# A change to a kernel

A Trainium2 kernel in raw Bass. Each change is traced through the code before it is run; then its result is given, and at the end why.

## The inputs

The reference program's inputs, by name, type and shape:

~~~text
x: float32 [2, 512, 128]
ctx_768: float32 [2, 32, 96]
L0_xattn_Wq: float32 [128, 128]
L0_xattn_bq: float32 [128]
L0_xattn_Wk: float32 [128, 96]
L0_xattn_bk: float32 [128]
L0_xattn_Wv: float32 [128, 96]
L0_xattn_bv: float32 [128]
L0_xattn_Wo: float32 [128, 128]
L0_xattn_bo: float32 [128]
L0_ffn_norm_scale: float32 [128]
L0_ffn_wg: float32 [128, 16]
L0_ffn_bg: float32 [16]
L0_ffn_w1: float32 [16, 128, 256]
L0_ffn_b1: float32 [16, 256]
L0_ffn_w2: float32 [16, 128, 128]
L0_ffn_b2: float32 [16, 128]
~~~

## The kernel

This version passes the check below.

~~~python
import concourse.bass as bass
from concourse import mybir
from contextlib import ExitStack
FP32 = mybir.dt.float32
FP32R = mybir.dt.float32r
BF16 = mybir.dt.bfloat16
U32 = mybir.dt.uint32
ALU = mybir.AluOpType
ACT = mybir.ActivationFunctionType
AX = mybir.AxisListType
B = 2
T = 4
P = 128
N = T * P
D = 128
C = 96
KV = 32
H = 16
HD = D // H
G = 4
HG = H // G
VW = HD + 1
E = 16
I = 128
K = 4
TOP = 8
SCALE = 1.0 / float(HD) ** 0.5
EPS = 1e-5
LIMIT = 7.0
ALPHA = 1.702
GELU_AT_LIMIT = LIMIT / (1.0 + 2.718281828459045 ** (-ALPHA * LIMIT))
PACK = {}
_at = 0
for _name, _n in (("wqT", D), ("woT", D), ("ident", P), ("wg", E), ("head_mask", H), ("group_mask", HG),
                  ("iota", E), ("bq", 1), ("norm_scale", 1)):
    PACK[_name] = (_at, _at + _n)
    _at += _n
PACK_COLS = _at
CTX = {"wkT": (0, D), "wvT": (D, 2 * D), "ctxT": (2 * D, 2 * D + B * KV)}
CTX_COLS = 2 * D + B * KV
W1 = 2 * I
Q = 4
QUADS = E // Q
def build(nc, x, pack, ctx, rows, b2, w1, w2, b1, out):
    gate_rows = nc.dram_tensor("gate_rows", (E, B, N), FP32).ap()
    st = ExitStack()
    with st:
        def sb(name, shape, dt=FP32):
            return st.enter_context(nc.sbuf_tensor(name, shape, dt))
        def sem(name):
            return st.enter_context(nc.semaphore(name))
        x_sb = sb("x_sb", [P, B, T, D])
        pk = sb("pk", [P, PACK_COLS])
        cx = sb("cx", [C + 1, CTX_COLS])
        row_sb = sb("row_sb", [P, D + E])
        b2_sb = sb("b2_sb", [E, D])
        w1_sb = sb("w1_sb", [D, E * W1])
        b1_sb = sb("b1_sb", [I, 2 * E])
        b1p = sb("b1p", [I, E])
        def par(name):
            return pk[:, PACK[name][0]:PACK[name][1]]
        def cpar(name):
            return cx[:, CTX[name][0]:CTX[name][1]]
        ident = par("ident")
        half = sb("half", [P, T])
        ctx4 = sb("ctx4", [C + 1, B, G, KV])
        KT = sb("KT", [D, B, KV])
        KBD = sb("KBD", [D, B, H, KV])
        VBD = sb("VBD", [P, B, G, HG, VW])
        xb = sb("xb", [P, B, T, D])
        stats = sb("stats", [P, B, T, 6])
        mv = sb("mv", [P, B, T, 2])
        ve = sb("ve", [P, B, T])
        rstd = sb("rstd", [P, B, T])
        xl = sb("xl", [P, B, T, D])
        xlT = sb("xlT", [D, B, N])
        qT = sb("qT", [D, B, N])
        mx = sb("mx", [P, B, T, H])
        sd = sb("sd", [P, B, T, H * KV])
        pr = sb("pr", [P, B, T, H * KV])
        pT = sb("pT", [P, B, T, G * P])
        rs = sb("rs", [P, B, T, H])
        on = sb("on", [P, B, T, D])
        oT = sb("oT", [D, B, N])
        x1 = sb("x1", [P, B, T, D])
        stats2 = sb("stats2", [P, B, T, 6])
        mv2 = sb("mv2", [P, B, T, 2])
        v2a = sb("v2a", [P, B, T])
        v2b = sb("v2b", [P, B, T])
        r12 = sb("r12", [P, B, T])
        r1 = sb("r1", [P, B, T])
        r1p = sb("r1p", [P, B, T])
        mr = sb("mr", [P, B, T])
        nmr = sb("nmr", [P, B, T])
        xn = sb("xn", [P, B, T, D])
        base = sb("base", [P, B, T, D])
        baseT = sb("baseT", [D, B, N])
        xh = sb("xh", [D, B, N], FP32R)
        xlo = sb("xlo", [D, B, N], FP32R)
        wgh = sb("wgh", [D, E], FP32R)
        wgl = sb("wgl", [D, E], FP32R)
        lg = sb("lg", [P, B, T, E])
        top = sb("top", [P, B, T, TOP])
        idx = sb("idx", [P, B, T, TOP], U32)
        idf = sb("idf", [P, B, T, K])
        td = sb("td", [P, B, T, K])
        te = sb("te", [P, B, T, K])
        ts = sb("ts", [P, B, T])
        tr = sb("tr", [P, B, T])
        gk = sb("gk", [P, B, T, K])
        oh = sb("oh", [P, B, T * K, E])
        og = sb("og", [P, B, T * K, E])
        gate = sb("gate", [P, B, T, E])
        gT = sb("gT", [E, B, N])
        w1h = [sb(f"w1h{s}", [D, W1], FP32R) for s in range(Q)]
        w1l = [sb(f"w1l{s}", [D, W1], FP32R) for s in range(Q)]
        w2s = [sb(f"w2s{s}", [I, D]) for s in range(Q)]
        gates_sb = [[sb(f"gates{b}{s}", [P, N]) for s in range(Q)] for b in range(B)]
        NS = 4
        ge = [sb(f"ge{s}", [I, N]) for s in range(NS)]
        bt = [sb(f"bt{s}", [I, N]) for s in range(NS)]
        pg = [sb(f"pg{s}", [I, N]) for s in range(NS)]
        sg = [sb(f"sg{s}", [I, N]) for s in range(NS)]
        o_sb = sb("o_sb", [D, B, N])
        warm = sb("warm", [P, N], BF16)
        bank = [st.enter_context(nc.psum_tensor(f"bank{i}", [P, N], FP32)) for i in range(8)]
        XT, QW = bank[0], bank[1]
        SC = bank[2:6]
        PT = bank[6:8]
        XNT = [bank[2], bank[6]]
        BST = [bank[3], bank[7]]
        LGP = [bank[4], bank[6]]
        GTP = [bank[5], bank[7]]
        ACC = bank[0:2]
        HB = bank[2:4]
        HA = bank[4:6]
        pk_in = sem("pk_in")
        x_in = [sem(f"x_in{b}") for b in range(B)]
        ctx_in = sem("ctx_in")
        rows_in = sem("rows_in")
        b1_in = sem("b1_in")
        b2_in = sem("b2_in")
        w1_in = [sem(f"w1_in{q}") for q in range(QUADS)]
        w2_in = [sem(f"w2_in{s}") for s in range(Q)]
        gates_in = [[sem(f"gates_in{b}{s}") for s in range(Q)] for b in range(B)]
        half_set = sem("half_set"); warm_set = sem("warm_set")
        ctx4_made = sem("ctx4_made"); kv_psum = sem("kv_psum"); kt_made = sem("kt_made")
        kbd_made = sem("kbd_made"); vbd_made = sem("vbd_made"); xb_made = sem("xb_made")
        stats_made = sem("stats_made"); mv_made = sem("mv_made"); ve_made = sem("ve_made")
        rstd_made = sem("rstd_made"); xl_made = sem("xl_made"); xlT_psum = sem("xlT_psum")
        xlT_made = sem("xlT_made"); q_psum = sem("q_psum"); q_made = sem("q_made")
        scores_psum = sem("scores_psum"); mx_made = sem("mx_made"); sd_made = sem("sd_made")
        pr_made = sem("pr_made"); pT_psum = sem("pT_psum"); pT_made = sem("pT_made"); pv_psum = sem("pv_psum")
        rs_made = sem("rs_made"); on_made = sem("on_made"); oT_psum = sem("oT_psum"); oT_made = sem("oT_made")
        wo_psum = sem("wo_psum"); x1_made = sem("x1_made"); stats2_made = sem("stats2_made")
        mv2_made = sem("mv2_made"); v2a_made = sem("v2a_made"); v2b_made = sem("v2b_made")
        r12_made = sem("r12_made"); r1_made = sem("r1_made"); mr_made = sem("mr_made"); nmr_made = sem("nmr_made")
        xn_made = sem("xn_made"); base_made = sem("base_made"); xnT_psum = sem("xnT_psum")
        baseT_psum = sem("baseT_psum"); baseT_made = sem("baseT_made")
        wgh_made = sem("wgh_made"); wgl_made = sem("wgl_made"); xh_made = sem("xh_made"); xlo_made = sem("xlo_made")
        lg_psum = sem("lg_psum"); lg_made = sem("lg_made"); top_made = sem("top_made"); idx_made = sem("idx_made")
        idf_made = sem("idf_made"); td_made = sem("td_made"); te_made = sem("te_made"); ts_made = sem("ts_made")
        tr_made = sem("tr_made"); gk_made = sem("gk_made"); oh_made = sem("oh_made"); og_made = sem("og_made")
        gate_made = sem("gate_made"); gT_psum = sem("gT_psum"); gT_made = sem("gT_made")
        gates_out = [sem(f"gates_out{b}") for b in range(B)]
        b1p_made = sem("b1p_made")
        first_w1h = sem("first_w1h"); first_w1l = sem("first_w1l")
        w1h_made = sem("w1h_made"); w1l_made = sem("w1l_made")
        hb_psum = sem("hb_psum"); ha_psum = sem("ha_psum")
        ge_made = sem("ge_made"); bt_made = sem("bt_made"); pg_made = sem("pg_made"); sg_made = sem("sg_made")
        down_done = sem("down_done"); o_made = sem("o_made")
        out_done = [sem(f"out_done{b}") for b in range(B)]
        def raw_w1(e):
            return w1_sb[:, bass.ds(e * W1, W1)]
        block = st.enter_context(nc.Block())
        @block.sync
        def _(sp):
            sp.dma_start(x_sb[:, 0], x[0].rearrange("(p t) c -> p t c", t=T)).then_inc(x_in[0], 16)
            sp.dma_start(x_sb[:, 1], x[1].rearrange("(p t) c -> p t c", t=T)).then_inc(x_in[1], 16)
            sp.dma_start(row_sb[:, 0:D], rows[0:D].partition_broadcast(P)).then_inc(rows_in, 16)
            sp.dma_start(row_sb[:, D:D + E], rows[D:D + E].partition_broadcast(P)).then_inc(rows_in, 16)
            for q in range(QUADS):
                sp.dma_start(w1_sb[:, q * Q * W1:(q + 1) * Q * W1],
                             w1[:, q * Q * W1:(q + 1) * Q * W1]).then_inc(w1_in[q], 16)
                if q == 0:
                    for s in range(Q):
                        sp.dma_start(w2s[s][:], w2[s]).then_inc(w2_in[s], 16)
                    sp.dma_start(b1_sb[:], b1).then_inc(b1_in, 16)
                    sp.dma_start(b2_sb[:], b2).then_inc(b2_in, 16)
            for b in range(B):
                sp.wait_ge(gT_made, b + 1)
                sp.dma_start(gate_rows[:, b], gT[:, b]).then_inc(gates_out[b], 16)
                sp.wait_ge(gates_out[b], 16)
                for s in range(Q):
                    sp.dma_start(gates_sb[b][s][:], gate_rows[s, b].partition_broadcast(P)
                                 ).then_inc(gates_in[b][s], 16)
            with sp.Fori(0, QUADS - 1) as q:
                for b in range(B):
                    for s in range(Q):
                        sp.wait_ge(pg_made, q * (B * Q) + (b * Q + s + 1))
                        sp.dma_start(gates_sb[b][s][:],
                                     gate_rows[bass.ds(q * Q + (Q + s), 1), b].partition_broadcast(P)
                                     ).then_inc(gates_in[b][s], 16)
                        if b == B - 1:
                            sp.wait_ge(down_done, q * (B * Q) + (b * Q + s + 1))
                            sp.dma_start(w2s[s][:], w2[bass.ds(q * Q + (Q + s), 1)].rearrange("a i d -> (a i) d")
                                         ).then_inc(w2_in[s], 16)
            for b in range(B):
                sp.wait_ge(o_made, b + 1)
                sp.dma_start(out[:, b], o_sb[:, b]).then_inc(out_done[b], 16)
            for b in range(B):
                sp.wait_ge(out_done[b], 16)
        @block.gpsimd
        def _(pool):
            nc.gpsimd.memset(half[:], -0.5).then_inc(half_set, 1)
            pool.wait_ge(half_set, 1)
            for b in range(B):
                pool.wait_ge(ve_made, b + 1)
                nc.gpsimd.tensor_tensor(rstd[:, b], ve[:, b], half[:], ALU.pow).then_inc(rstd_made, 1)
            pool.wait_ge(rows_in, 32)
            for b in range(B):
                pool.wait_ge(x_in[b], 16)
                nc.gpsimd.tensor_tensor(xb[:, b], x_sb[:, b],
                                        row_sb[:, 0:D].unsqueeze(1).to_broadcast([P, T, D]),
                                        ALU.add).then_inc(xb_made, 1)
            pool.wait_ge(pk_in, 16)
            nc.gpsimd.tensor_copy(wgh[:], par("wg")).then_inc(wgh_made, 1)
            pool.wait_ge(wgh_made, 1)
            nc.gpsimd.tensor_tensor(wgl[:], par("wg"), wgh[:].bitcast(FP32), ALU.subtract).then_inc(wgl_made, 1)
            pool.wait_ge(w1_in[0], 16)
            for s in range(Q):
                nc.gpsimd.tensor_copy(w1h[s][:], raw_w1(s)).then_inc(first_w1h, 1)
                pool.wait_ge(first_w1h, s + 1)
                nc.gpsimd.tensor_tensor(w1l[s][:], raw_w1(s), w1h[s][:].bitcast(FP32),
                                        ALU.subtract).then_inc(first_w1l, 1)
            pool.wait_ge(b1_in, 16)
            nc.gpsimd.tensor_scalar(b1p[:], b1_sb[:, E:2 * E], 1.0, None, ALU.add).then_inc(b1p_made, 1)
            for b in range(B):
                pool.wait_ge(v2b_made, b + 1)
                nc.gpsimd.tensor_tensor(r12[:, b], v2b[:, b], half[:], ALU.pow).then_inc(r12_made, 1)
                pool.wait_ge(v2a_made, b + 1)
                nc.gpsimd.tensor_tensor(r1[:, b], v2a[:, b], half[:], ALU.pow).then_inc(r1_made, 1)
                pool.wait_ge(r1_made, b + 1)
                nc.gpsimd.tensor_tensor(mr[:, b], mv2[:, b, :, 0], r1[:, b], ALU.mult).then_inc(mr_made, 1)
                nc.gpsimd.tensor_scalar(r1p[:, b], r1[:, b], 1.0, None, ALU.add).then_inc(nmr_made, 1)
                pool.wait_ge(mr_made, b + 1)
                nc.gpsimd.tensor_scalar(nmr[:, b], mr[:, b], -1.0, None, ALU.mult).then_inc(nmr_made, 1)
        @block.vector
        def _(dve):
            def moments(b):
                dve.wait_ge(x_in[b], 16)
                for t in range(T):
                    nc.vector.bn_stats(stats[:, b, t], x_sb[:, b, t]).then_inc(stats_made, 1)
                for t in range(T):
                    dve.wait_ge(stats_made, b * T + t + 1)
                    nc.vector.bn_aggr(mv[:, b, t], stats[:, b, t]).then_inc(mv_made, 1)
                dve.wait_ge(mv_made, T * (b + 1))
                nc.vector.tensor_scalar(ve[:, b], mv[:, b, :, 1], EPS, None, ALU.add).then_inc(ve_made, 1)
            def normalise(b):
                dve.wait_ge(rstd_made, b + 1)
                for t in range(T):
                    nc.vector.tensor_scalar(xl[:, b, t], x_sb[:, b, t], mv[:, b, t, 0:1], rstd[:, b, t:t + 1],
                                            ALU.subtract, ALU.mult).then_inc(xl_made, 1)
            def maximum(n):
                dve.wait_ge(scores_psum, n + 1)
                nc.vector.tensor_reduce(mx[:, n // T, n % T], SC[n % T][:].rearrange("p (h k) -> p h k", h=H),
                                        AX.X, ALU.max).then_inc(mx_made, 1)
            def less_maximum(n):
                dve.wait_ge(mx_made, n + 1)
                nc.vector.tensor_tensor(sd[:, n // T, n % T].rearrange("p (h k) -> p h k", h=H),
                                        SC[n % T][:].rearrange("p (h k) -> p h k", h=H),
                                        mx[:, n // T, n % T].unsqueeze(2).to_broadcast([P, H, KV]),
                                        ALU.subtract).then_inc(sd_made, 1)
            def one_over_sum(n):
                dve.wait_ge(pv_psum, n + 1)
                nc.vector.reciprocal(rs[:, n // T, n % T],
                                     PT[n % 2][:, 0:H * VW].rearrange("p (h d) -> p h d", h=H)[:, :, HD]
                                     ).then_inc(rs_made, 1)
            def divide(n):
                dve.wait_ge(rs_made, n + 1)
                nc.vector.tensor_tensor(on[:, n // T, n % T].rearrange("p (h d) -> p h d", h=H),
                                        PT[n % 2][:, 0:H * VW].rearrange("p (h d) -> p h d", h=H)[:, :, 0:HD],
                                        rs[:, n // T, n % T].unsqueeze(2).to_broadcast([P, H, HD]),
                                        ALU.mult).then_inc(on_made, 1)
            def residual(b):
                dve.wait_ge(wo_psum, b + 1)
                dve.wait_ge(xb_made, b + 1)
                nc.vector.tensor_tensor(x1[:, b], QW[:].rearrange("p (t c) -> p t c", t=T), xb[:, b],
                                        ALU.add).then_inc(x1_made, 1)
                dve.wait_ge(x1_made, b + 1)
                for t in range(T):
                    nc.vector.bn_stats(stats2[:, b, t], x1[:, b, t]).then_inc(stats2_made, 1)
                for t in range(T):
                    dve.wait_ge(stats2_made, b * T + t + 1)
                    nc.vector.bn_aggr(mv2[:, b, t], stats2[:, b, t]).then_inc(mv2_made, 1)
                dve.wait_ge(mv2_made, T * (b + 1))
                nc.vector.tensor_scalar(v2b[:, b], mv2[:, b, :, 1], 1.0 + EPS, EPS * EPS, ALU.mult,
                                        ALU.add).then_inc(v2b_made, 1)
                nc.vector.tensor_scalar(v2a[:, b], mv2[:, b, :, 1], EPS, None, ALU.add).then_inc(v2a_made, 1)
            def renormalise(b):
                dve.wait_ge(r12_made, b + 1)
                for t in range(T):
                    nc.vector.tensor_scalar(xn[:, b, t], x1[:, b, t], mv2[:, b, t, 0:1], r12[:, b, t:t + 1],
                                            ALU.subtract, ALU.mult).then_inc(xn_made, 1)
            def low_part(b):
                dve.wait_ge(xh_made, b + 1)
                nc.vector.scalar_tensor_tensor(xlo[:, b], XNT[b][:], par("norm_scale"), xh[:, b].bitcast(FP32),
                                               ALU.mult, ALU.subtract).then_inc(xlo_made, 1)
            def choose(b):
                dve.wait_ge(lg_psum, b + 1)
                nc.vector.tensor_tensor(lg[:, b], LGP[b][:, 0:T * E].rearrange("p (t e) -> p t e", t=T),
                                        row_sb[:, D:D + E].unsqueeze(1).to_broadcast([P, T, E]),
                                        ALU.add).then_inc(lg_made, 1)
                dve.wait_ge(lg_made, b + 1)
                for t in range(T):
                    nc.vector.max(top[:, b, t], lg[:, b, t]).then_inc(top_made, 1)
                dve.wait_ge(top_made, T * (b + 1))
                nc.vector.tensor_tensor(td[:, b], top[:, b, :, 0:K], top[:, b, :, 0:1].to_broadcast([P, T, K]),
                                        ALU.subtract).then_inc(td_made, 1)
                for t in range(T):
                    nc.vector.max_index(idx[:, b, t], top[:, b, t], lg[:, b, t]).then_inc(idx_made, 1)
                dve.wait_ge(idx_made, T * (b + 1))
                nc.vector.tensor_copy(idf[:, b], idx[:, b, :, 0:K]).then_inc(idf_made, 1)
                dve.wait_ge(te_made, b + 1)
                nc.vector.tensor_reduce(ts[:, b], te[:, b], AX.X, ALU.add).then_inc(ts_made, 1)
            def weigh(b):
                dve.wait_ge(idf_made, b + 1)
                nc.vector.tensor_tensor(oh[:, b], par("iota").unsqueeze(1).to_broadcast([P, T * K, E]),
                                        idf[:, b].rearrange("p t k -> p (t k)").unsqueeze(2)
                                        .to_broadcast([P, T * K, E]), ALU.is_equal).then_inc(oh_made, 1)
                dve.wait_ge(ts_made, b + 1)
                nc.vector.reciprocal(tr[:, b], ts[:, b]).then_inc(tr_made, 1)
                dve.wait_ge(tr_made, b + 1)
                nc.vector.tensor_tensor(gk[:, b], te[:, b], tr[:, b].unsqueeze(2).to_broadcast([P, T, K]),
                                        ALU.mult).then_inc(gk_made, 1)
                dve.wait_ge(gk_made, b + 1)
                dve.wait_ge(oh_made, b + 1)
                nc.vector.tensor_tensor(og[:, b], oh[:, b],
                                        gk[:, b].rearrange("p t k -> p (t k)").unsqueeze(2)
                                        .to_broadcast([P, T * K, E]), ALU.mult).then_inc(og_made, 1)
                dve.wait_ge(og_made, b + 1)
                nc.vector.tensor_reduce(gate[:, b], og[:, b].rearrange("p (t k) e -> p t e k", t=T),
                                        AX.X, ALU.add).then_inc(gate_made, 1)
            def upper(n, j, e):
                dve.wait_ge(hb_psum, n + 1)
                nc.vector.tensor_scalar(bt[j % NS][:], HB[j % 2][:], b1p[:, bass.ds(e, 1)], LIMIT + 1.0,
                                        ALU.add, ALU.min).then_inc(bt_made, 1)
            def gated(n, j, q):
                dve.wait_ge(bt_made, n + 1)
                dve.wait_ge(gates_in[j // Q][j % Q], q * 16 + 16)
                nc.vector.scalar_tensor_tensor(pg[j % NS][:], bt[j % NS][:], 1.0 - LIMIT, gates_sb[j // Q][j % Q][:],
                                               ALU.max, ALU.mult).then_inc(pg_made, 1)
            def product(n, j):
                dve.wait_ge(ge_made, n + 1)
                dve.wait_ge(pg_made, n + 1)
                nc.vector.scalar_tensor_tensor(sg[j % NS][:], ge[j % NS][:], GELU_AT_LIMIT, pg[j % NS][:],
                                               ALU.min, ALU.mult).then_inc(sg_made, 1)
            nc.vector.memset(warm[:], 0.0).then_inc(warm_set, 1)
            moments(0)
            dve.wait_ge(ctx_in, 16)
            nc.vector.tensor_copy(ctx4[:], cpar("ctxT").rearrange("c (b k) -> c b k", b=B).unsqueeze(2)
                                  .to_broadcast([C + 1, B, G, KV])).then_inc(ctx4_made, 1)
            normalise(0)
            moments(1)
            dve.wait_ge(kv_psum, 1)
            nc.vector.tensor_copy(KT[:], PT[0][:, 0:B * KV].rearrange("p (b k) -> p b k", b=B)).then_inc(kt_made, 1)
            dve.wait_ge(kt_made, 1)
            dve.wait_ge(pk_in, 16)
            for b in range(B):
                nc.vector.tensor_tensor(KBD[:, b], KT[:, b].unsqueeze(1).to_broadcast([D, H, KV]),
                                        par("head_mask").unsqueeze(2).to_broadcast([D, H, KV]),
                                        ALU.mult).then_inc(kbd_made, 1)
            normalise(1)
            dve.wait_ge(kv_psum, 2)
            for b in range(B):
                for g in range(G):
                    nc.vector.tensor_tensor(
                        VBD[:, b, g, :, 0:HD],
                        PT[1][:, b * D + g * 32:b * D + g * 32 + 32].rearrange("p (j d) -> p j d", d=HD),
                        par("group_mask").unsqueeze(2).to_broadcast([P, HG, HD]), ALU.mult).then_inc(vbd_made, 1)
                nc.vector.tensor_copy(VBD[:, b, :, :, HD], par("group_mask").unsqueeze(1)
                                      .to_broadcast([P, G, HG])).then_inc(vbd_made, 1)
            for n in range(B * T + 3):
                if n >= 3:
                    one_over_sum(n - 3)
                if n < B * T:
                    maximum(n)
                if n >= 3:
                    divide(n - 3)
                if 1 <= n <= B * T:
                    less_maximum(n - 1)
                if n == B * T:
                    residual(0)
            dve.wait_ge(rows_in, 32)
            renormalise(0)
            residual(1)
            low_part(0)
            choose(0)
            renormalise(1)
            weigh(0)
            dve.wait_ge(b1p_made, 1)
            upper(0, 0, 0)
            low_part(1)
            gated(0, 0, 0)
            upper(1, 1, 1)
            choose(1)
            product(0, 0)
            gated(1, 1, 0)
            weigh(1)
            for j in (2, 3):
                upper(j, j, j)
                product(j - 1, j - 1)
                gated(j, j, 0)
            def step(q, k):
                n, j = q * (B * Q) + (Q + k), (Q + k) % (B * Q)
                later = k // Q
                upper(n, j, q * Q + (Q * later + j % Q))
                product(n - 1, (j - 1) % (B * Q))
                gated(n, j, q + later)
            with dve.Fori(0, QUADS - 1) as q:
                for k in range(B * Q):
                    step(q, k)
                    if 1 <= k <= Q:
                        s = k - 1
                        dve.wait_ge(w1h_made, q * Q + (s + 1))
                        nc.vector.tensor_tensor(w1l[s][:], raw_w1(q * Q + (Q + s)), w1h[s][:].bitcast(FP32),
                                                ALU.subtract).then_inc(w1l_made, 1)
            for k in range(Q):
                step(QUADS - 1, k)
            product(B * E - 1, B * Q - 1)
            for b in range(B):
                dve.wait_ge(down_done, B * E - Q * (B - 1 - b))
                dve.wait_ge(baseT_made, b + 1)
                nc.vector.tensor_tensor(o_sb[:, b], ACC[b][:], baseT[:, b], ALU.add).then_inc(o_made, 1)
        @block.scalar
        def _(act):
            act.dma_start(cx[:], ctx).then_inc(ctx_in, 16)
            act.dma_start(pk[:], pack).then_inc(pk_in, 16)
            nc.scalar.preload_act_table(ACT.Exp)
            def query(b):
                act.wait_ge(xlT_psum, b + 1)
                nc.scalar.copy(xlT[:, b], XT[:]).then_inc(xlT_made, 1)
                act.wait_ge(q_psum, b + 1)
                nc.scalar.activation(qT[:, b], QW[:], ACT.Identity, bias=par("bq")).then_inc(q_made, 1)
            def exponential(n):
                act.wait_ge(sd_made, n + 1)
                nc.scalar.activation(pr[:, n // T, n % T], sd[:, n // T, n % T], ACT.Exp,
                                     scale=SCALE).then_inc(pr_made, 1)
            def out_of_psum(n):
                act.wait_ge(pT_psum, n + 1)
                nc.scalar.copy(pT[:, n // T, n % T], PT[n % 2][:]).then_inc(pT_made, 1)
            def output(b):
                act.wait_ge(oT_psum, b + 1)
                nc.scalar.copy(oT[:, b], XT[:]).then_inc(oT_made, 1)
            def bases(b):
                act.wait_ge(nmr_made, 2 * (b + 1))
                for t in range(T):
                    nc.scalar.activation(base[:, b, t], x1[:, b, t], ACT.Identity, bias=nmr[:, b, t:t + 1],
                                         scale=r1p[:, b, t:t + 1]).then_inc(base_made, 1)
            def high_part(b):
                act.wait_ge(xnT_psum, b + 1)
                nc.scalar.activation(xh[:, b], XNT[b][:], ACT.Copy, scale=par("norm_scale")).then_inc(xh_made, 1)
            def base_out(b):
                act.wait_ge(baseT_psum, b + 1)
                nc.scalar.copy(baseT[:, b], BST[b][:]).then_inc(baseT_made, 1)
            def choice(b):
                act.wait_ge(td_made, b + 1)
                nc.scalar.activation(te[:, b], td[:, b], ACT.Exp).then_inc(te_made, 1)
            def gates(b):
                act.wait_ge(gT_psum, b + 1)
                nc.scalar.copy(gT[:, b], GTP[b][0:E, :]).then_inc(gT_made, 1)
            def activate(n, j, e):
                act.wait_ge(ha_psum, n + 1)
                nc.scalar.activation(ge[j % NS][:], HA[j % 2][:], ACT.Gelu_apprx_sigmoid,
                                     bias=b1_sb[:, bass.ds(e, 1)]).then_inc(ge_made, 1)
            act.wait_ge(pk_in, 16)
            query(0)
            query(1)
            for n in range(B * T + 1):
                if n < B * T:
                    exponential(n)
                if n:
                    out_of_psum(n - 1)
                if n == B * T - 1:
                    output(0)
            output(1)
            high_part(0)
            bases(0)
            choice(0)
            base_out(0)
            high_part(1)
            gates(0)
            act.wait_ge(b1_in, 16)
            activate(0, 0, 0)
            choice(1)
            bases(1)
            base_out(1)
            gates(1)
            for j in range(1, Q):
                activate(j, j, j)
            def step(q, k):
                n, j = q * (B * Q) + (Q + k), (Q + k) % (B * Q)
                activate(n, j, q * Q + (Q * (k // Q) + j % Q))
            for q in range(1, QUADS):
                act.wait_ge(w1_in[q], 16)
            with act.Fori(0, QUADS - 1) as q:
                for k in range(B * Q):
                    step(q, k)
                    if k < Q:
                        nc.scalar.copy(w1h[k][:], raw_w1(q * Q + (Q + k))).then_inc(w1h_made, 1)
            for k in range(Q):
                step(QUADS - 1, k)
        @block.tensor
        def _(pe):
            def warm_up(count):
                for _ in range(count):
                    nc.tensor.matmul(SC[0][:], warm[:, 0:P], warm[:], start=True, stop=True)
            def project(b):
                for t in range(T):
                    pe.wait_ge(xl_made, b * T + t + 1)
                    if b and t == 0:
                        pe.wait_ge(xlT_made, b)
                    last = nc.tensor.transpose(XT[:, t * P:(t + 1) * P], xl[:, b, t], ident)
                last.then_inc(xlT_psum, 1)
            def queries(b):
                pe.wait_ge(xlT_made, b + 1)
                if b:
                    pe.wait_ge(q_made, b)
                nc.tensor.matmul(QW[:], par("wqT"), xlT[:, b], start=True, stop=True).then_inc(q_psum, 1)
            def scores(n):
                b, t = n // T, n % T
                if t == 0:
                    pe.wait_ge(q_made, b + 1)
                    pe.wait_ge(kbd_made, b + 1)
                if b:
                    pe.wait_ge(sd_made, n - T + 1)
                nc.tensor.matmul(SC[t][:], qT[:, b, t * P:(t + 1) * P], KBD[:, b].rearrange("p h k -> p (h k)"),
                                 start=True, stop=True).then_inc(scores_psum, 1)
            def transpose_probs(n):
                pe.wait_ge(pr_made, n + 1)
                if n >= 2:
                    pe.wait_ge(on_made, n - 1)
                for g in range(G):
                    last = nc.tensor.transpose(PT[n % 2][:, g * P:(g + 1) * P],
                                               pr[:, n // T, n % T, g * P:(g + 1) * P], ident)
                last.then_inc(pT_psum, 1)
            def values(n):
                pe.wait_ge(pT_made, n + 1)
                for g in range(G):
                    last = nc.tensor.matmul(PT[n % 2][:, g * HG * VW:(g + 1) * HG * VW],
                                            pT[:, n // T, n % T, g * P:(g + 1) * P],
                                            VBD[:, n // T, g].rearrange("p j d -> p (j d)"), start=True, stop=True)
                last.then_inc(pv_psum, 1)
            def transpose_output(b):
                for t in range(T):
                    pe.wait_ge(on_made, b * T + t + 1)
                    last = nc.tensor.transpose(XT[:, t * P:(t + 1) * P], on[:, b, t], ident)
                last.then_inc(oT_psum, 1)
            def combine(b):
                pe.wait_ge(oT_made, b + 1)
                if b:
                    pe.wait_ge(x1_made, b)
                for t in range(T):
                    last = nc.tensor.matmul(QW[:, t * P:(t + 1) * P], oT[:, b, t * P:(t + 1) * P], par("woT"),
                                            start=True, stop=True)
                last.then_inc(wo_psum, 1)
            def transpose_xn(b):
                for t in range(T):
                    pe.wait_ge(xn_made, b * T + t + 1)
                    last = nc.tensor.transpose(XNT[b][:, t * P:(t + 1) * P], xn[:, b, t], ident)
                last.then_inc(xnT_psum, 1)
            def transpose_base(b):
                pe.wait_ge(base_made, T * (b + 1))
                for t in range(T):
                    last = nc.tensor.transpose(BST[b][:, t * P:(t + 1) * P], base[:, b, t], ident)
                last.then_inc(baseT_psum, 1)
            def logits(b):
                pe.wait_ge(xh_made, b + 1)
                pe.wait_ge(xlo_made, b + 1)
                pe.wait_ge(wgl_made, 1)
                for t in range(T):
                    o, c = LGP[b][:, t * E:(t + 1) * E], slice(t * P, (t + 1) * P)
                    nc.tensor.matmul(o, xh[:, b, c], wgh[:], start=True, stop=False)
                    nc.tensor.matmul(o, xlo[:, b, c], wgh[:], start=False, stop=False)
                    last = nc.tensor.matmul(o, xh[:, b, c], wgl[:], start=False, stop=True)
                last.then_inc(lg_psum, 1)
            def transpose_gates(b):
                pe.wait_ge(gate_made, b + 1)
                if b:
                    pe.wait_ge(baseT_made, b + 1)
                for t in range(T):
                    last = nc.tensor.transpose(GTP[b][0:E, t * P:(t + 1) * P], gate[:, b, t], ident)
                last.then_inc(gT_psum, 1)
            def bias_term(b):
                pe.wait_ge(gT_made, b + 1)
                pe.wait_ge(b2_in, 16)
                nc.tensor.matmul(ACC[b][:], b2_sb[:], gT[:, b], start=True, stop=False, skip_group_check=True)
            def up(n, j):
                s, b = j % Q, j // Q
                for cols, dst, done, read in ((slice(I, 2 * I), HB[j % 2], hb_psum, bt_made),
                                              (slice(0, I), HA[j % 2], ha_psum, ge_made)):
                    if not isinstance(n, int) or n >= 2:
                        pe.wait_ge(read, n - 1)
                    nc.tensor.matmul(dst[:], w1h[s][:, cols], xh[:, b], start=True, stop=False)
                    nc.tensor.matmul(dst[:], w1h[s][:, cols], xlo[:, b], start=False, stop=False)
                    nc.tensor.matmul(dst[:], w1l[s][:, cols], xh[:, b], start=False, stop=True).then_inc(done, 1)
            def down(n, j, q, last=False):
                s, b = j % Q, j // Q
                pe.wait_ge(sg_made, n + 1)
                if b == 0:
                    pe.wait_ge(w2_in[s], q * 16 + 16)
                nc.tensor.matmul(ACC[b][:], w2s[s][:], sg[j % NS][:], start=False, stop=last,
                                 skip_group_check=True).then_inc(down_done, 1)
            pe.wait_ge(warm_set, 1)
            warm_up(5)
            pe.wait_ge(ctx_in, 16)
            pe.wait_ge(ctx4_made, 1)
            nc.tensor.matmul(PT[0][:, 0:B * KV], cpar("wkT"), cpar("ctxT"), start=True, stop=True).then_inc(kv_psum, 1)
            for b in range(B):
                last = nc.tensor.matmul(PT[1][:, b * D:(b + 1) * D], ctx4[:, b].rearrange("c g k -> c (g k)"),
                                        cpar("wvT"), start=True, stop=True)
            last.then_inc(kv_psum, 1)
            pe.wait_ge(pk_in, 16)
            project(0)
            queries(0)
            project(1)
            scores(0)
            scores(1)
            queries(1)
            pe.wait_ge(vbd_made, (G + 1) * B)
            for n in range(B * T + 1):
                if n < B * T:
                    transpose_probs(n)
                if n + 2 < B * T:
                    scores(n + 2)
                if n:
                    values(n - 1)
                if n == B * T - 2:
                    transpose_output(0)
                if n == B * T - 1:
                    combine(0)
            transpose_output(1)
            transpose_xn(0)
            combine(1)
            logits(0)
            transpose_base(0)
            transpose_xn(1)
            pe.wait_ge(lg_made, 1)
            pe.wait_ge(first_w1l, Q)
            pe.wait_ge(baseT_made, 1)
            transpose_gates(0)
            up(0, 0)
            logits(1)
            pe.wait_ge(x1_made, 2)
            bias_term(0)
            pe.wait_ge(gT_made, 1)
            up(1, 1)
            transpose_base(1)
            down(0, 0, 0)
            up(2, 2)
            transpose_gates(1)
            down(1, 1, 0)
            up(3, 3)
            bias_term(1)
            def step(q, k):
                n, j = q * (B * Q) + (Q + k), (Q + k) % (B * Q)
                if k >= Q:
                    pe.wait_ge(w1l_made, q * Q + (k - Q + 1))
                up(n, j)
                down(n - 2, (j - 2) % (B * Q), q + (1 if k - 2 >= Q else 0))
            with pe.Fori(0, QUADS - 1) as q:
                for k in range(B * Q):
                    step(q, k)
            for k in range(Q):
                step(QUADS - 1, k)
            for n in (B * E - 2, B * E - 1):
                down(n, n % (B * Q), QUADS - 1, last=True)
def kernel(x, ctx_768, L0_xattn_Wq, L0_xattn_bq, L0_xattn_Wk, L0_xattn_bk, L0_xattn_Wv, L0_xattn_bv,
           L0_xattn_Wo, L0_xattn_bo, L0_ffn_norm_scale, L0_ffn_wg, L0_ffn_bg, L0_ffn_w1, L0_ffn_b1,
           L0_ffn_w2, L0_ffn_b2):
    import numpy as np
    import concourse.bacc as bacc
    from concourse.bass_utils import run_bass_kernel_spmd
    a = [np.asarray(v) for v in (x, ctx_768, L0_xattn_Wq, L0_xattn_bq, L0_xattn_Wk, L0_xattn_bk, L0_xattn_Wv,
                                 L0_xattn_bv, L0_xattn_Wo, L0_xattn_bo, L0_ffn_norm_scale, L0_ffn_wg, L0_ffn_bg,
                                 L0_ffn_w1, L0_ffn_b1, L0_ffn_w2, L0_ffn_b2)]
    x, ctx, wq, bq, wk, bk, wv, bv, wo, bo, ns, wg, bg, w1, b1, w2, b2 = a
    f = np.float32
    p = np.arange(P)
    ident = np.eye(P, dtype=f)
    head_mask = (p[:, None] // HD == np.arange(H)[None]).astype(f)
    group_mask = (p[:, None] // KV == np.arange(HG)[None]).astype(f)
    iota = np.broadcast_to(np.arange(E, dtype=f), (P, E))
    pack = np.concatenate([wq.T, wo.T, ident, wg, head_mask, group_mask, iota, bq[:, None], ns[:, None]], axis=1)
    ctx_pack = np.concatenate([
        np.concatenate([wk.T, bk[None]], axis=0),
        np.concatenate([wv.T, bv[None]], axis=0),
        np.concatenate([ctx.reshape(B * KV, C).T, np.ones((1, B * KV), f)], axis=0)], axis=1)
    w1s = w1.reshape(E, D, I, 2).transpose(1, 0, 3, 2).reshape(D, E * W1)
    b1s = b1.reshape(E, I, 2).transpose(1, 2, 0).reshape(I, 2 * E)
    rows = np.concatenate([bo, bg])
    arrays = {"x": x, "pack": pack, "ctx": ctx_pack, "rows": rows, "b2": b2, "w1": w1s, "w2": w2,
              "b1": b1s}
    arrays = {k: np.ascontiguousarray(v) for k, v in arrays.items()}
    nc = bacc.Bacc("TRN2", target_bir_lowering=False, num_devices=1)
    args = [nc.dram_tensor(f"in_{k}", v.shape, mybir.dt.from_np(v.dtype), kind="ExternalInput").ap()
            for k, v in arrays.items()]
    out = nc.dram_tensor("out", (D, B, N), FP32, kind="ExternalOutput").ap()
    build(nc, *args, out)
    r = run_bass_kernel_spmd(nc, [{f"in_{k}": v for k, v in arrays.items()}], core_ids=[0])
    got = r.results[0]["out"]
    return np.ascontiguousarray(got.reshape(D, B, T, P).transpose(1, 3, 2, 0).reshape(B, N, D))
~~~

## The check

Each version is built for the chip and then run in the instruction-level simulator with its race detector on. The run must end, and the outputs must be finite and agree with the reference within bounds. A version can fail by a data race, a semaphore race, a deadlock, NaN or inf, wrong values, a read of memory that it has not written, or a refusal by the build. The simulator fills memory that was never written with NaN and refuses most reads of bytes that still belong to an earlier tile. The race detector takes semaphore waits and drains, with what follows from them, as order. Queue order serves between TensorE's matmuls and transposes, except in the row-tile case below; on another engine it does not order a compute instruction's write after an earlier compute instruction's read, whatever the distance. It also counts as data races, when nothing orders them, two engines on one PSUM bank and 32-partition quadrant, reads included; two matmuls from different row tiles of one tiling mode into one bank and quadrant; and two Pool instructions in which different Q7 cores both read or both write the same 16 partitions, the cores being counted from each operand's start partition. A wait on an engine's compute instruction covers its earlier compute instructions. Most reads of SBUF or PSUM bytes last written under another tensor's name are refused, padding included.

## Change 1, to the kernel above

~~~diff
--- before.py
+++ after.py
@@ -23,6 +23,7 @@
 E = 16
 I = 128
 K = 4
+LAG = 4
 TOP = 8
 SCALE = 1.0 / float(HD) ** 0.5
 EPS = 1e-5
@@ -127,10 +128,10 @@
         XT, QW = bank[0], bank[1]
         SC = bank[2:6]
         PT = bank[6:8]
-        XNT = [bank[2], bank[6]]
-        BST = [bank[3], bank[7]]
-        LGP = [bank[4], bank[6]]
-        GTP = [bank[5], bank[7]]
+        XNT = [bank[2], bank[7]]
+        LGP = [bank[3], bank[6]]
+        GTP = [bank[6], bank[6]]
+        BST = [bank[6], bank[7]]
         ACC = bank[0:2]
         HB = bank[2:4]
         HA = bank[4:6]
@@ -189,11 +190,12 @@
                     sp.dma_start(b2_sb[:], b2).then_inc(b2_in, 16)
             for b in range(B):
                 sp.wait_ge(gT_made, b + 1)
+                for s in range(Q):
+                    sp.dma_start(gates_sb[b][s][:], gT[s:s + 1, b].to_broadcast([P, N])
+                                 ).then_inc(gates_in[b][s], 16)
                 sp.dma_start(gate_rows[:, b], gT[:, b]).then_inc(gates_out[b], 16)
+            for b in range(B):
                 sp.wait_ge(gates_out[b], 16)
-                for s in range(Q):
-                    sp.dma_start(gates_sb[b][s][:], gate_rows[s, b].partition_broadcast(P)
-                                 ).then_inc(gates_in[b][s], 16)
             with sp.Fori(0, QUADS - 1) as q:
                 for b in range(B):
                     for s in range(Q):
@@ -321,9 +323,9 @@
                     nc.vector.max_index(idx[:, b, t], top[:, b, t], lg[:, b, t]).then_inc(idx_made, 1)
                 dve.wait_ge(idx_made, T * (b + 1))
                 nc.vector.tensor_copy(idf[:, b], idx[:, b, :, 0:K]).then_inc(idf_made, 1)
+            def weigh(b):
                 dve.wait_ge(te_made, b + 1)
                 nc.vector.tensor_reduce(ts[:, b], te[:, b], AX.X, ALU.add).then_inc(ts_made, 1)
-            def weigh(b):
                 dve.wait_ge(idf_made, b + 1)
                 nc.vector.tensor_tensor(oh[:, b], par("iota").unsqueeze(1).to_broadcast([P, T * K, E]),
                                         idf[:, b].rearrange("p t k -> p (t k)").unsqueeze(2)
@@ -380,16 +382,16 @@
                         par("group_mask").unsqueeze(2).to_broadcast([P, HG, HD]), ALU.mult).then_inc(vbd_made, 1)
                 nc.vector.tensor_copy(VBD[:, b, :, :, HD], par("group_mask").unsqueeze(1)
                                       .to_broadcast([P, G, HG])).then_inc(vbd_made, 1)
-            for n in range(B * T + 3):
-                if n >= 3:
-                    one_over_sum(n - 3)
+            for n in range(B * T + LAG):
+                if n >= LAG:
+                    one_over_sum(n - LAG)
+                if 1 <= n <= B * T:
+                    less_maximum(n - 1)
+                if n >= LAG:
+                    divide(n - LAG)
                 if n < B * T:
                     maximum(n)
-                if n >= 3:
-                    divide(n - 3)
-                if 1 <= n <= B * T:
-                    less_maximum(n - 1)
-                if n == B * T:
+                if n == T + LAG + 1:
                     residual(0)
             dve.wait_ge(rows_in, 32)
             renormalise(0)
@@ -399,13 +401,13 @@
             renormalise(1)
             weigh(0)
             dve.wait_ge(b1p_made, 1)
+            low_part(1)
             upper(0, 0, 0)
-            low_part(1)
-            gated(0, 0, 0)
             upper(1, 1, 1)
             choose(1)
+            gated(0, 0, 0)
+            gated(1, 1, 0)
             product(0, 0)
-            gated(1, 1, 0)
             weigh(1)
             for j in (2, 3):
                 upper(j, j, j)
@@ -430,7 +432,7 @@
             product(B * E - 1, B * Q - 1)
             for b in range(B):
                 dve.wait_ge(down_done, B * E - Q * (B - 1 - b))
-                dve.wait_ge(baseT_made, b + 1)
+                dve.wait_ge(baseT_made, B)
                 nc.vector.tensor_tensor(o_sb[:, b], ACC[b][:], baseT[:, b], ALU.add).then_inc(o_made, 1)
         @block.scalar
         def _(act):
@@ -461,7 +463,7 @@
                 act.wait_ge(xnT_psum, b + 1)
                 nc.scalar.activation(xh[:, b], XNT[b][:], ACT.Copy, scale=par("norm_scale")).then_inc(xh_made, 1)
             def base_out(b):
-                act.wait_ge(baseT_psum, b + 1)
+                act.wait_ge(baseT_psum, B - b)
                 nc.scalar.copy(baseT[:, b], BST[b][:]).then_inc(baseT_made, 1)
             def choice(b):
                 act.wait_ge(td_made, b + 1)
@@ -485,19 +487,20 @@
                     output(0)
             output(1)
             high_part(0)
+            choice(0)
             bases(0)
-            choice(0)
-            base_out(0)
             high_part(1)
             gates(0)
             act.wait_ge(b1_in, 16)
             activate(0, 0, 0)
+            activate(1, 1, 1)
             choice(1)
             bases(1)
+            activate(2, 2, 2)
+            gates(1)
+            activate(3, 3, 3)
             base_out(1)
-            gates(1)
-            for j in range(1, Q):
-                activate(j, j, j)
+            base_out(0)
             def step(q, k):
                 n, j = q * (B * Q) + (Q + k), (Q + k) % (B * Q)
                 activate(n, j, q * Q + (Q * (k // Q) + j % Q))
@@ -571,6 +574,8 @@
                 last.then_inc(xnT_psum, 1)
             def transpose_base(b):
                 pe.wait_ge(base_made, T * (b + 1))
+                if b == 0:
+                    pe.wait_ge(gT_made, 2)
                 for t in range(T):
                     last = nc.tensor.transpose(BST[b][:, t * P:(t + 1) * P], base[:, b, t], ident)
                 last.then_inc(baseT_psum, 1)
@@ -578,6 +583,8 @@
                 pe.wait_ge(xh_made, b + 1)
                 pe.wait_ge(xlo_made, b + 1)
                 pe.wait_ge(wgl_made, 1)
+                if b:
+                    pe.wait_ge(gT_made, 1)
                 for t in range(T):
                     o, c = LGP[b][:, t * E:(t + 1) * E], slice(t * P, (t + 1) * P)
                     nc.tensor.matmul(o, xh[:, b, c], wgh[:], start=True, stop=False)
@@ -587,16 +594,20 @@
             def transpose_gates(b):
                 pe.wait_ge(gate_made, b + 1)
                 if b:
-                    pe.wait_ge(baseT_made, b + 1)
+                    pe.wait_ge(lg_made, 2)
                 for t in range(T):
                     last = nc.tensor.transpose(GTP[b][0:E, t * P:(t + 1) * P], gate[:, b, t], ident)
                 last.then_inc(gT_psum, 1)
             def bias_term(b):
                 pe.wait_ge(gT_made, b + 1)
                 pe.wait_ge(b2_in, 16)
+                pe.wait_ge(x1_made, 2)
                 nc.tensor.matmul(ACC[b][:], b2_sb[:], gT[:, b], start=True, stop=False, skip_group_check=True)
             def up(n, j):
                 s, b = j % Q, j // Q
+                if isinstance(n, int) and n < Q:
+                    pe.wait_ge(first_w1l, n + 1)
+                    pe.wait_ge(lg_made, 1)
                 for cols, dst, done, read in ((slice(I, 2 * I), HB[j % 2], hb_psum, bt_made),
                                               (slice(0, I), HA[j % 2], ha_psum, ge_made)):
                     if not isinstance(n, int) or n >= 2:
@@ -624,44 +635,38 @@
             project(0)
             queries(0)
             project(1)
-            scores(0)
-            scores(1)
-            queries(1)
             pe.wait_ge(vbd_made, (G + 1) * B)
-            for n in range(B * T + 1):
+            for n in range(B * T + 3):
+                if n == T - 1:
+                    queries(1)
                 if n < B * T:
-                    transpose_probs(n)
-                if n + 2 < B * T:
-                    scores(n + 2)
-                if n:
-                    values(n - 1)
-                if n == B * T - 2:
+                    scores(n)
+                if n >= 3:
+                    values(n - 3)
+                if 2 <= n < B * T + 2:
+                    transpose_probs(n - 2)
+                if n == T + LAG:
                     transpose_output(0)
-                if n == B * T - 1:
+                if n == T + LAG + 1:
                     combine(0)
             transpose_output(1)
             transpose_xn(0)
             combine(1)
             logits(0)
-            transpose_base(0)
+            up(0, 0)
             transpose_xn(1)
-            pe.wait_ge(lg_made, 1)
-            pe.wait_ge(first_w1l, Q)
-            pe.wait_ge(baseT_made, 1)
             transpose_gates(0)
-            up(0, 0)
+            up(1, 1)
             logits(1)
-            pe.wait_ge(x1_made, 2)
             bias_term(0)
-            pe.wait_ge(gT_made, 1)
-            up(1, 1)
-            transpose_base(1)
             down(0, 0, 0)
             up(2, 2)
             transpose_gates(1)
             down(1, 1, 0)
             up(3, 3)
+            transpose_base(1)
             bias_term(1)
+            transpose_base(0)
             def step(q, k):
                 n, j = q * (B * Q) + (Q + k), (Q + k) % (B * Q)
                 if k >= Q:
~~~

### Trace

1. The hunks, in order.
- `LAG = 4` is a new constant.
- Bank map: XNT becomes banks 2, 7; LGP 3, 6; GTP 6, 6; BST 6, 7.
- SP: the first `gates_sb` loads read `gT[s:s+1, b].to_broadcast([P, N])` in SBUF instead of `gate_rows`. The `gates_out` waits move to a loop afterwards.
- DVE: the `te_made` wait and the `ts` reduce move from `choose` to `weigh`.
- DVE attention loop: 12 trips, with the order one_over_sum(n-4), less_maximum(n-1), divide(n-4), maximum(n). `residual(0)` runs at n = 9.
- DVE router and expert order: `low_part(1)`, `gated` and `product` are reordered. The final wait is `baseT_made >= 2`.
- ACT: `base_out(b)` waits `baseT_psum >= B - b`. The tail after `high_part(0)` is reordered.
- PE: waits are added or changed in `transpose_base`, `logits`, `transpose_gates`, `bias_term` and `up`.
- PE attention loop: 11 trips, with `queries(1)` moved inside at n = 3, scores(n), values(n-3) and transpose_probs(n-2). The tail is reordered.

2. New operand. Is the SBUF broadcast source written and legal? SP waits `gT_made >= b + 1`, incremented by ACT's copy that writes `gT[:, b]` under that name. The source is one row, [1, N], repeated to [128, 512]. The Trainium skill's DMA page says that a DMA source may repeat, and the destination names each element once. `gate_rows` is read later only in the `Fori`, after both `gates_out` waits. The write precedes the read through `sp.wait_ge(gates_out[b], 16)`. No fault is visible.

3. PE attention start. PE issues `project(0)`, `queries(0)`, `project(1)`, then `pe.wait_ge(vbd_made, (G + 1) * B)`, which is 10.
- `project(1)` waits `xlT_made >= 1`, which ACT's `query(0)` supplies.
- DVE reaches the VBD block without any score: it needs `kv_psum`, `pk_in` and `rstd_made`. VBD takes 4 + 1 instructions for each b, 10 in all. The wait closes.
- KT and VBD have been read out of PT[0] and PT[1] by then, so PT may be written.

4. PE trips by hand, with T = 4 and B * T = 8.
- n = 0: scores(0) waits `q_made >= 1` and `kbd_made >= 1`. It writes bank 2.
- n = 1: scores(1), bank 3.
- n = 2: scores(2), bank 4, then `if 2 <= n < B * T + 2: transpose_probs(n - 2)`, which is transpose_probs(0). Its first line is `pe.wait_ge(pr_made, n + 1)`, that is `pr_made >= 1`.
- n = 3: `if n == T - 1: queries(1)`, scores(3), values(0), transpose_probs(1).

5. Who raises `pr_made` to 1? Only ACT's `exponential(0)`. The ACT stream there has no hunk: `query(0)`, `query(1)`, then the loop whose first trip calls `exponential(0)`. `query(1)` does this:
- `act.wait_ge(xlT_psum, b + 1)`, which is 2 and is met by `project(1)`;
- the copy into `xlT[:, 1]`;
- `act.wait_ge(q_psum, b + 1)`, which is `q_psum >= 2`.

6. Who raises `q_psum` to 2? Only `queries(b)` increments it, once a call. `queries(0)` gives 1. `queries(1)` now sits at trip n = 3 of the PE loop, after transpose_probs(0) in trip 2. Could another call come earlier? The old call before the loop, after `scores(1)`, is removed, and none replaces it. T is 4, so `T - 1` is 3 and not 2.

7. The cycle follows. PE at trip 2 waits `pr_made >= 1`. ACT gives that only after `q_psum >= 2`. PE gives that only in trip 3. A wait holds its own stream, and neither engine has another stream that could supply the increment. In the old order `queries(1)` preceded `transpose_probs(0)`, which is what kept the cycle open.

8. Does another engine end it? DVE does maximum(0), less_maximum(0), maximum(1), less_maximum(1), maximum(2), less_maximum(2), then waits in maximum(3) for `scores_psum >= 4`, with three given. `sd_made` reaches 3, so the input of `exponential(0)` is ready but ACT is not there. Pool passes its setup and waits for `v2b_made`. SP waits for `gT_made`. All five streams stop.

9. Races before the stop.
- Scores go to banks 2, 3 and 4, one write each. DVE reads each after its `scores_psum` wait, and no bank is rewritten.
- The warm-up writes to bank 2 precede scores(0) on the TensorE queue, where queue order serves.
- ACT reads XT for `xlT[:, 1]` after `xlT_psum >= 2`, and PE does not write XT again before the stop.
- QW is read by ACT after `q_psum >= 1`, with no second write.
No race comes first.

10. The rest of the attention schedule, had the stop not occurred. transpose_probs(m) waits `on_made >= m - 1`. divide(m-2) sits in DVE trip m + 2 and needs values(m-2) from PE trip m + 1, so that closes. transpose_output(0) in PE trip 8 needs divide(3) from DVE trip 7. combine(0) in trip 9 needs `oT_made >= 1`, which ACT gives in its trip 7 after out_of_psum(6). residual(0) follows divide(5) in DVE trip 9. The LAG arithmetic holds.

11. The shared bank 6, briefly.
- transpose_gates(0) follows the last PT[0] read, since transpose_output(1) waited `on_made >= 8`.
- logits(1) waits `gT_made >= 1`.
- transpose_gates(1) waits `lg_made >= 2`.
- transpose_base(0) waits `gT_made >= 2`.
For bank 7, transpose_xn(1) is read by `high_part(1)` and `low_part(1)`. `logits(1)` waits for both, ahead of transpose_base(1). These close.

12. Weighing. The cycle between `q_psum` and `pr_made` depends on no timing: every schedule reaches it, in the third trip of the PE loop. The only thing that could precede it is a refusal by the build, and the single new operand form, the one-row broadcast source, gives no ground for one. The forecast is a deadlock, with PE in transpose_probs(0) and ACT in query(1).

Verdict before the run: it deadlocks (chance of passing: 2 in 100).

### Result

The version was refused by the build.

~~~text
ValueError: Cannot broadcast partition dimension for SBTensorHandle or PSumTensorHandle
  line 714, in kernel: build(nc, *args, out)
  line 177, in build: @block.sync
  line 194, in _: sp.dma_start(gates_sb[b][s][:], gT[s:s + 1, b].to_broadcast([P, N])
~~~

## Trying a fix

The message says that the partition dimension of an on-chip tensor cannot be broadcast. Line 194 is SP's `gT[s:s + 1, b].to_broadcast([P, N])`: it asks for one SBUF partition to be repeated 128 times, and change 1 introduced it. The four loads need a source that may repeat, such as the DRAM row `gate_rows[s, b].partition_broadcast(P)`, read once `gates_out[b]` shows it written. Restoring that block uses a form that already builds; a reshaped SBUF source would put partition steps in a later dimension. No other `to_broadcast` widens partitions. Behind the refusal stands the cycle of steps 4 to 7: `queries(1)` in trip 3 follows `transpose_probs(0)` in trip 2. It must move to trip 2, ahead of that call, still inside the loop.

~~~diff
--- before.py
+++ after.py
@@ -191,10 +191,9 @@
             for b in range(B):
                 sp.wait_ge(gT_made, b + 1)
+                sp.dma_start(gate_rows[:, b], gT[:, b]).then_inc(gates_out[b], 16)
+                sp.wait_ge(gates_out[b], 16)
                 for s in range(Q):
-                    sp.dma_start(gates_sb[b][s][:], gT[s:s + 1, b].to_broadcast([P, N])
+                    sp.dma_start(gates_sb[b][s][:], gate_rows[s, b].partition_broadcast(P)
                                  ).then_inc(gates_in[b][s], 16)
-                sp.dma_start(gate_rows[:, b], gT[:, b]).then_inc(gates_out[b], 16)
-            for b in range(B):
-                sp.wait_ge(gates_out[b], 16)
             with sp.Fori(0, QUADS - 1) as q:
                 for b in range(B):
@@ -638,5 +637,5 @@
             pe.wait_ge(vbd_made, (G + 1) * B)
             for n in range(B * T + 3):
-                if n == T - 1:
+                if n == T - 2:
                     queries(1)
                 if n < B * T:
~~~

The DRAM source and its wait stood in the passing kernel. In trip 2 `queries(1)` needs `xlT_made >= 2` and `q_made >= 1`, both given without `transpose_probs(0)`; ACT then leaves `query(1)` and raises `pr_made`. The risk lies in what has never run: the LAG schedule, and banks 6 and 7 shared by gates, logits and bases. Recounted, `transpose_base(1)`, then `bias_term(1)`, then `transpose_base(0)` close with `base_out`, so a pass is likely. Chance of passing: 90 in 100.

The patched version passed the check.

The run confirms the two hunks together, neither tested alone; the patched version was not run on a chip. The patch cures both faults but gives up the direct load from `gT`, with its postponed `gates_out` waits. "It must move to trip 2" is too strong: trip 0 or 1 would also precede `transpose_probs(0)`. The remark on a reshaped source is wrong: the source's repeat would step by 0.

## Why change 1 failed

The rule that decides the case is the builder's, stated by the message: dim 0 of an SBUF or PSUM tensor cannot be widened by a broadcast. It is applied while SP's block is traced, before any semaphore schedule exists. Before the change the spread over partitions started from the DRAM tensor `gate_rows`, which is not under that rule.

The second fault was read from the code and not run: a stream must issue what another engine's wait needs before it blocks on a result that this engine gives only after that wait. The old call of `queries(1)`, ahead of the loop, kept to that.

On a chip. The build refuses this version, so no program exists and nothing reaches a chip.

The trace in hindsight. Step 2 went wrong. It quoted the shape "[1, N], repeated to [128, 512]" and cleared it with the DMA page's remark that a source may repeat. That remark concerns what a DMA may read; it does not say that the builder's `to_broadcast` accepts an SBUF partition dimension. Step 12 repeated the error: the new form "gives no ground" for a refusal.

The printed code gave a warning. Every other `to_broadcast` on an SBUF tensor keeps its partition count, and each spread over partitions in the kernel before the change, such as `rows[0:D].partition_broadcast(P)`, starts from DRAM. This pattern is a warning rather than proof; the message supplies the rule.

Steps 4 to 7 hold as a reading of the waits. Ranking that cycle as met first was wrong, because a refusal while the block is traced precedes any execution. The patched version removes both faults at once, so its pass does not show the cycle by itself.

To carry over. When a change puts `to_broadcast` on an SBUF or PSUM tensor, for instance in place of a DRAM row read by `partition_broadcast`, check whether dim 0 grows: the builder refuses to broadcast the partition dimension of an SBUF or PSUM tensor, whatever a DMA source may otherwise repeat.
